# A change to a kernel

A Trainium2 kernel in raw Bass. Each change is traced through the code before it is run; then its result is given, and at the end why.

## The inputs

From the reference program:

~~~python
kernel_name = 'mk_xattn_ffn_d1_seqx_r8_f7d8eb'
~~~

The reference program's inputs, by name, type and shape:

~~~text
x: float32 [32, 56, 128]
ctx_1024: float32 [32, 1500, 128]
mask_BxSxS2_bf1: bool [32, 56, 1500]
L0_xattn_Wk: float32 [128, 128]
L0_xattn_bk: float32 [128]
L0_xattn_Wq: float32 [128, 128]
L0_xattn_bq: float32 [128]
L0_xattn_Wv: float32 [128, 128]
L0_xattn_bv: float32 [128]
L0_xattn_Wo: float32 [128, 128]
L0_xattn_bo: float32 [128]
L0_ffn_gate_w: float32 [128, 8]
L0_ffn_gate_b: float32 [8]
L0_ffn_w1: float32 [8, 128, 512]
L0_ffn_b1: float32 [8, 512]
L0_ffn_w2: float32 [8, 512, 128]
L0_ffn_b2: float32 [8, 128]
~~~

## The kernel

This version passes the check below. Parts that the changes do not touch are left out, as marked.

~~~python
from contextlib import ExitStack
import numpy as np
import concourse.bass as bass
from concourse import mybir
B, S, S2, D = 32, 56, 1500, 128
H, HD = 16, 8
E, FF, TOP_K = 8, 512, 2
CAP = int(1.25 * B * S / E)
FULL, REST, STACK = 2, 32, 4
SLOTS = 128 * FULL + REST
RESTS = E // STACK
HIDS = STACK + 1
PAD = 64
PAIRS = B // 2
GP = 2
GROUPS = PAIRS // GP
GT = GP * 2 * PAD
UNITS = 2 * PAIRS
KEYS = S + 1
HP = H // 2
SLAB, SLABS = 32, 4
SH = SLAB // HD
VW = 2 * (HD + 1)
FC = FF // 128
WEIGHT, TOKEN, LOWER, MEAN, RSTD = D, D + E, D + E + 1, D + E + 2, D + E + 3
REC = D + E + 4
SINGLE = PAIRS - 5
ROUTED = [(0, 1)] + [(n, 2) for n in range(1, SINGLE, 2)] + [(n, 1) for n in range(SINGLE, PAIRS)]
ROUTE_OF = {first + i: r for r, (first, size) in enumerate(ROUTED) for i in range(size)}
LAST_OF = {first + size - 1: r for r, (first, size) in enumerate(ROUTED)}
RANKS_IN = {5: 0} | {last + 4: r for last, r in LAST_OF.items() if 0 < last <= SINGLE}
ZR, ZC = 3, 512
N_DST = TOP_K * PAIRS * 128
FAR = 8192.0
GONE = -1.0e30
CHUNKS = [(0, 8), (8, 5), (13, 3)]
KQ = 4
KCH = 25
N_KCH = S2 // KQ // KCH
WARM_START, WARM_SCATTER, WARM_LANDING = 11, 4, 5
CB_BEFORE, CB_VALID, CB_CAUSAL, CB_BASE, CB_ONE = 128, 256, 384, 384 + S, 384 + S + GP * E
CB = CB_ONE + 128
WQK_LAST, WQK_HEAD, WQK_EXPERT, WQK_TOKEN = 2 * D + 3, 2 * D + 3 + E, 2 * D + 3 + E + SH, 2 * D + 3 + 2 * E + SH
WQK_ROW, WQK_OWN = WQK_TOKEN + PAIRS, WQK_TOKEN + PAIRS + RESTS
WQK = WQK_OWN + RESTS * STACK
OUT = D + E
WVO_GB, WVO_BO = 2 * D + E, 2 * D + E + GP * E
WVO = WVO_BO + D
WG_GATE, WG_CENTRE, WG_BO = D, D + E, 2 * D + E
WG = WG_BO + 1
SCALE = float(1.0 / np.sqrt(np.float32(HD)))
# ... lines 52 to 73 left out
PLACE = bank_order()
def wait(eng, sem, value):
    if value <= 0:
        return
    eng.wait_ge(sem, value)
def hold(eng, passed):
    eng.sem_inc(passed, 1)
def build(nc, x, x_t, ctx_t, ctx, mask, wqk, wvo, wg, consts_b, w1, b1, w2, b2, out):
    f32, bf16, i32, u8 = mybir.dt.float32, mybir.dt.bfloat16, mybir.dt.int32, mybir.dt.uint8
    ALU, ACT, X = mybir.AluOpType, mybir.ActivationFunctionType, mybir.AxisListType.X
    add, sub, mult = ALU.add, ALU.subtract, ALU.mult
    with ExitStack() as stack:
        def sb(name, shape, dt=f32):
            return stack.enter_context(nc.sbuf_tensor(name, shape, dt))
        def sem(name):
            return stack.enter_context(nc.semaphore(name))
        def dram(name, shape, dt=f32):
            return nc.dram_tensor(name, shape, dt, kind="Internal").ap()
# ... lines 92 to 97 left out
        ident_b, before, valid = cb[:, 0:128], cb[:, CB_BEFORE:CB_BEFORE + 128], cb[:, CB_VALID:CB_VALID + 128]
# ... lines 99 to 117 left out
        b2_s = sb("b2_s", [128, E, D])
# ... lines 119 to 150 left out
        shares = sb("shares", [128, TOP_K, PAIRS, E])
        taken = sb("taken", [128, PAIRS, E], bf16)
        earlier = sb("earlier", [128, PAIRS, E], bf16)
        over = sb("over", [128, PAIRS, E])
        slot_e = sb("slot_e", [128, PAIRS, E])
        slot_k = sb("slot_k", [128, TOP_K, PAIRS, E])
        slot_i = sb("slot_i", [128, TOP_K, PAIRS], i32)
        w1_s = sb("w1_s", [128, E, FF])
        w2_s = sb("w2_s", [128, E, FC, D])
        xg = sb("xg", [128, E, FULL, REC])
        xr = sb("xr", [128, RESTS, REC])
        xgT = sb("xgT", [128, E, SLOTS])
        hid = [sb(f"hid{i}", [128, FC, SLOTS]) for i in range(HIDS)]
        b2w = sb("b2w", [128, FULL, D])
        ow = [sb(f"ow{i}", [128, FULL, D]) for i in range(2)]
        dst_i = [sb(f"dst_i{i}", [128, FULL], i32) for i in range(2)]
        upper = sb("upper", [128, FULL])
        b2_rest = sb("b2_rest", [128, RESTS, D])
        rest_own, rest_upper = sb("rest_own", [128, RESTS, STACK]), sb("rest_upper", [128, RESTS])
        rest_w, rest_i = sb("rest_w", [128, RESTS]), sb("rest_i", [128, RESTS], i32)
        rest_b2w, rest_ow = sb("rest_b2w", [128, RESTS, D]), sb("rest_ow", [128, RESTS, D])
        zeros, empty = sb("zeros", [128, ZC]), sb("empty", [128, ZR, REC])
        chosen = sb("chosen", [128, TOP_K, PAIRS, D])
        keys_c = chosen[:].rearrange("p k n d -> p (k n) d")[:, 0:KCH, :]
        score_p = stack.enter_context(nc.psum_tensor("score_p", [128, SLABS, 512], f32))
        bank = [score_p[:, i, :] for i in range(SLABS)]
        bank += [stack.enter_context(nc.psum_tensor(f"bank{i}", [128, 512], f32)) for i in range(SLABS, 8)]
        named = dict(zip("EFGH", bank[0:SLABS])) | {b: t[:, :] for b, t in zip("ABCD", bank[4:8])}
        score_v = score_p[:, :, 0:SH * KEYS].rearrange("q i (h k) -> q i h k", k=KEYS)
        x_in = [sem(f"x_in{i}") for i in range(3)]
        ctx_in = [sem(f"ctx_in{i}") for i in range(3)]
# ... lines 182 to 209 left out
        xg_in = [sem(f"xg_in{e}") for e in range(E)]
        xgn_d, xrn_d = sem("xgn_d"), sem("xrn_d")
        xgT_d, xgT_ev, up_d, hid_a, hid_v = (sem(n) for n in ("xgT_d", "xgT_ev", "up_d", "hid_a", "hid_v"))
        down_d, b2w_d, upper_d, dst_d, ow_d = (sem(n) for n in ("down_d", "b2w_d", "upper_d", "dst_d", "ow_d"))
        xr_in, xrT_d, xrT_ev, rest_step, rest_set, rest_down_d, rest_ow_d, b2_rest_in = (
            sem(n) for n in ("xr_in", "xrT_d", "xrT_ev", "rest_step", "rest_set", "rest_down_d", "rest_ow_d", "b2_rest_in"))
        comb_out = [sem(f"comb_out{i}") for i in range(2)]
# ... lines 217 to 224 left out
        def at(kind, t):
            return named[PLACE[kind, t][0]]
        def wait_filled(eng, kind, t):
            b, i = PLACE[kind, t]
            eng.wait_ge(filled[b], i + 1)
        def wait_emptied(eng, kind, t):
            b, i = PLACE[kind, t]
            eng.wait_ge(emptied[b], i + 1)
        def emptied_by(kind, t):
            return emptied[PLACE[kind, t][0]]
        def tile_in(sems, t):
            return sems[min(t, 2)]
        def x_tile_in(t):
            return x_in[0 if t == 0 else 1 if t < 3 else 2]
        def down(e, t):
            if e == E - 1:
                return bank[(4, 5)[t]][:, 0:D]
            return bank[6 + e % 2][:, D * t:D * (t + 1)]
        def rest_places():
            return [(e // STACK, e % STACK, e) for e in range(E)]
        def down_rest(k):
            return bank[(4, 7)[k]][:, 0:D]
        def load_upper(eng, c):
            n, size = CHUNKS[c]
            eng.dma_start(chosen[:, 1, n:n + size], choice_v[:, 1, n:n + size]).then_inc(upper_in[c], 16)
        def store(eng, c):
            n, size = CHUNKS[c]
            eng.wait_ge(out_d, c + 1)
            eng.dma_start(out[:, n:n + size, :], x2[:, n:n + size, 0:D]).then_inc(out_out, 16)
        @block.sync
        def _(sp):
            sp.dma_start(xs[:, 0:GP, :], x[:, 0:GP, :]).then_inc(x_in[0], 16)
            sp.dma_start(ctxT[:, 0:2 * GP], ctx_t[:, 0:2 * GP]).then_inc(ctx_in[0], 16)
            sp.dma_start(xs[:, GP:3 * GP, :], x[:, GP:3 * GP, :]).then_inc(x_in[1], 16)
            sp.dma_start(ctxT[:, 2 * GP:4 * GP], ctx_t[:, 2 * GP:4 * GP]).then_inc(ctx_in[1], 16)
            sp.dma_start(xs[:, 3 * GP:, :], x[:, 3 * GP:, :]).then_inc(x_in[2], 16)
            sp.dma_start(ctxT[:, 4 * GP:], ctx_t[:, 4 * GP:]).then_inc(ctx_in[2], 16)
# ... lines 262 to 267 left out
            for k in range(TOP_K):
                sp.dma_start(choice_d[N_DST // TOP_K * k:N_DST // TOP_K * (k + 1)].rearrange("(p b n) d -> p b (n d)", p=128, n=ZC // D),
                             zeros[:].unsqueeze(1).broadcast_to([128, PAIRS * D // ZC, ZC])).then_inc(choices_cleared, 16)
            sp.dma_start(b1_s[:], b1).then_inc(wb_in, 16)
            sp.dma_start(b2_s[:], b2.partition_broadcast(128).rearrange("p (e d) -> p e d", e=E)).then_inc(wb_in, 16)
            for k, c, e in rest_places():
                sp.dma_start(b2_rest[REST * c:REST * (c + 1), k, :], b2[D * e:D * (e + 1)].partition_broadcast(REST))\
# ... lines 275 to 278 left out
            for e in range(E):
                if e == 1:
                    sp.wait_ge(xg_in[0], 16)
                sp.dma_start(xg[:, e], slots_d[SLOTS * e:SLOTS * e + 128 * FULL].rearrange("(t p) r -> p t r", p=128))\
                    .then_inc(xg_in[e], 16)
                if e == 0:
                    sp.dma_start(xr[:, 1], slots_d.rearrange("(k c s) r -> k c s r", c=STACK, s=SLOTS)[1, :, 128 * FULL:])\
                        .then_inc(xr_more, 16)
            sp.wait_ge(comb_out[0], 16 * FULL * 4)
            sp.wait_ge(comb_out[1], 16 * FULL * 3)
            sp.wait_ge(comb_rest, 16 * 2)
            sp.dma_start(chosen[:, 0], choice_v[:, 0]).then_inc(lower_in, 16)
            sp.wait_ge(comb_out[1], 16 * FULL * 4)
            for c in range(len(CHUNKS)):
                load_upper(sp, c)
# ... lines 294 to 298 left out
        def _(pool):
# ... lines 300 to 311 left out
            def keep(tiles):
                n = tiles.stop - tiles.start
                gp.tensor_copy(mf[:, tiles, :], m8[:, tiles, :]).then_inc(mf_d, 1)
                pool.wait_ge(mf_d, 1 if tiles.start == 0 else 2)
                gp.tensor_tensor(mc[:, tiles, :], mf[:, tiles, :], causal.unsqueeze(1).broadcast_to([128, n, S]), mult)\
                    .then_inc(mask_d, 1)
            def power1(t):
                pairs = slice(GP * t, GP * (t + 1))
                pool.wait_ge(ve1_d, t + 1)
                gp.tensor_tensor(rs1[:, pairs], ve1[:, pairs], minus_half[:], ALU.pow).then_inc(rs1_d, 1)
            def normalise(t):
                pairs = slice(GP * t, GP * (t + 1))
                power1(t)
                pool.wait_ge(rs1_d, t + 1)
                pool.wait_ge(minus_d, t)
                gp.tensor_tensor(nb1[:, pairs], minus1[:, pairs], rs1[:, pairs], mult).then_inc(nb_d, 1)
                pool.wait_ge(nb_d, t)
                hold(pool, passed["pool"])
                for n in range(GP * t, GP * (t + 1)):
                    gp.tensor_scalar(xn[:, n, :], xs[:, n, :], rs1[:, n:n + 1], nb1[:, n:n + 1], mult, add).then_inc(xn_g, 1)
            def means():
                pool.wait_ge(flag_done, 1)
                flag = pool.value_load(all_gone[0:1, 0:1], min_val=0, max_val=1)
                with pool.If(flag > 0):
                    gp.memset(key_sum[:], 0.0).then_inc(slow_step, 1)
                    quarters = ctx.rearrange("b (w c k) d -> (b w) c k d", w=KQ, k=KCH)
                    with pool.Fori(0, N_KCH) as c:
# ... lines 339 to 342 left out
                        with pool.Fori(0, KCH) as k:
                            pool.wait_ge(slow_step, c * KCH + k + 1)
                            gp.tensor_tensor(key_sum[:], key_sum[:], keys_c[:, k, :], add).then_inc(slow_step, 1)
                    pool.wait_ge(slow_step, N_KCH * KCH + 1)
                    pool.dma_start(sums_d, key_sum[:]).then_inc(slow_dma, 16)
# ... lines 348 to 350 left out
                    for w in range(KQ):
                        gp.tensor_tensor(mean[:], mean[:], quarter[:, w, :], add).then_inc(slow_step, 1)
                        pool.wait_ge(slow_step, N_KCH * KCH + 2 + w)
                    gp.tensor_scalar(mean[:], mean[:], 1.0 / S2, None, mult).then_inc(slow_step, 1)
                    pool.wait_ge(slow_step, N_KCH * KCH + 2 + KQ)
                pool.sem_inc(mean_done, 1)
            def power2(n):
                pool.wait_ge(mv2_d, n + 1)
                gp.tensor_scalar(ve2[:, n:n + 1], x2[:, n, RSTD:RSTD + 1], 1e-5, None, add).then_inc(ve2_d, 1)
                pool.wait_ge(ve2_d, n + 1)
                gp.tensor_tensor(x2[:, n, RSTD:RSTD + 1], ve2[:, n:n + 1], minus_half[:, 0:1], ALU.pow).then_inc(rs2_d, 1)
            def weigh(r):
                first, size = ROUTED[r]
                tiles = slice(first, first + size)
                pool.wait_ge(onehot_d, r + 1)
                pool.wait_ge(ratio_d, first + size)
                pool.wait_ge(first_d, r + 1)
                gp.tensor_tensor(weight[:, 1, tiles], weight[:, 0, tiles], ratio[:, tiles], mult).then_inc(weigh_step, 1)
                pool.wait_ge(weigh_step, 2 * r + 1)
                gp.tensor_tensor(shares[:, :, tiles], onehot[:, :, tiles],
                                 weight[:, :, tiles].unsqueeze(3).broadcast_to([128, TOP_K, size, E]), mult).then_inc(weigh_step, 1)
                pool.wait_ge(weigh_step, 2 * r + 2)
                gp.tensor_tensor(x2[:, tiles, WEIGHT:WEIGHT + E], shares[:, 0, tiles], shares[:, 1, tiles], add).then_inc(weigh_d, 1)
            def count(r):
                first, size = ROUTED[r]
                pool.wait_ge(taken_d, r + 1)
                for n in range(first, first + size):
                    pool.wait_ge(earlier_d, n + 1)
                    gp.tensor_tensor(earlier[:, n + 1, :], earlier[:, n, :], taken[:, n, :], add).then_inc(earlier_d, 1)
            def scatter(n, k):
                r = ROUTE_OF[n]
# ... lines 382 to 394 left out
            def add_bo(t):
                gp.tensor_tensor(x2[:, GP * t:GP * (t + 1), 0:D], xs[:, GP * t:GP * (t + 1), :],
                                 bo_s.unsqueeze(1).broadcast_to([128, GP, D]), add).then_inc(xbo_d, 1)
            power1(0)
            pool.wait_ge(mask_in, 16)
# ... lines 400 to 403 left out
            pool.wait_ge(zeros_done, 1)
            gp.memset(empty[:, :, TOKEN], FAR).then_inc(empties_done, 1)
            pool.wait_ge(wqk_in, 16)
            gp.tensor_copy(x2[:, :, TOKEN], token).then_inc(token_d, 1)
            means()
            normalise(2)
# ... lines 410 to 446 left out
            pool.sem_inc(sent, 2)
            for n in range(SINGLE + 3, PAIRS):
                for k in range(TOP_K):
                    scatter(n, k)
                    pool.sem_inc(sent, 1)
            def scatter_results(rows, where, sem):
                hold(pool, passed["pool"])
                gp.indirect_dma_start(out=choice_d, out_offset=bass.IndirectOffsetOnAxis(ap=where, axis=0), in_=rows,
                                      in_offset=None, bounds_check=N_DST - 1, oob_is_err=False).then_inc(sem, 16)
            def send(e, i):
                if e == 0:
                    pool.wait_ge(choices_cleared, 16 * TOP_K)
                pool.wait_ge(dst_d, e + 1)
                for t in range(FULL):
                    pool.wait_ge(ow_d, FULL * e + t + 1)
                    scatter_results(ow[i][:, t, :], dst_i[i][:, t:t + 1], comb_out[i])
            def send_rest(k, done):
                pool.wait_ge(rest_set, 1)
                pool.wait_ge(rest_ow_d, done)
                scatter_results(rest_ow[:, k, :], rest_i[:, k:k + 1], comb_rest)
            for e in range(E - 1):
                send(e, e % 2)
                if e == STACK:
                    send_rest(0, 1)
            send_rest(1, 2)
            send(E - 1, (E - 1) % 2)
        @block.scalar
        def _(act):
            sc = nc.scalar
            act.dma_start(wqk_s[:], wqk).then_inc(wqk_in, 16)
            act.dma_start(m8[:], mask).then_inc(mask_in, 16)
# ... lines 478 to 482 left out
            def empty_queries(t):
                wait_filled(act, "q", t)
                wait(act, score_d, GP * (t - 1))
                sc.activation(queries[t % 2][:], at("q", t)[:, 0:GT], ACT.Identity, bias=bqs[:], scale=SCALE)\
                    .then_inc(emptied_by("q", t), 1)
            def copy_keys(t, first, size):
                for h in range(SH):
                    last = sc.activation(head_keys[t % 2][:, h, PAD * first:PAD * (first + size)]
                                         .rearrange("p (b k) -> p b k", k=PAD)[:, :, 0:S],
                                         at("k", t)[:, S * first:S * (first + size)].rearrange("p (b k) -> p b k", k=S),
                                         ACT.Identity, bias=bk_head[:, h:h + 1], scale=head_of[:, h:h + 1])
                return last
            def empty_keys(t):
                wait_filled(act, "k", t)
                wait(act, score_d, GP * (t - 1))
                copy_keys(t, 0, 2 * GP).then_inc(emptied_by("k", t), 1)
            def empty_norm(t):
                wait_filled(act, "norm", t)
                sc.activation(xnT[t % 2][:], at("norm", t)[:, 0:GT], ACT.Copy).then_inc(emptied_by("norm", t), 1)
            def copy_values(t, bank_part):
                projected = bank_part.rearrange("k (p h two d) -> k p h two d", p=GP, two=2, d=HD)
                for j in range(2):
                    for to in range(2):
                        last = sc.activation(vals[t % 2][PAD * to:PAD * (to + 1), j:2 * GP:2, :,
                                                         (HD + 1) * to:(HD + 1) * to + HD],
                                             projected[PAD * j:PAD * (j + 1), :, :, to, :], ACT.Copy)
                return last
            def empty_v(t):
                wait_filled(act, "v", t)
                wait_filled(act, "mix", GP * (t - 1) - 1)
                copy_values(t, at("v", t)[:, 0:GT]).then_inc(emptied_by("v", t), 1)
            def empty_y(n):
                wait_filled(act, "y", n)
                if n >= 2:
                    wait_filled(act, "out", n - 2)
                sc.activation(yT[:, 128 * (n % GP):128 * (n % GP + 1)], at("y", n)[:, 0:128], ACT.Identity, bias=bv_s)\
                    .then_inc(emptied_by("y", n), 1)
            def exponential(n):
                if not 0 <= n < PAIRS:
                    return
                for i, half in enumerate(("left", "right")):
                    wait_filled(act, half, n)
                    if n >= 2:
                        wait_filled(act, "mix", n - 2)
                    sc.activation(probsT[n % GP][:, 4 * i:4 * i + 4, :].rearrange("a h q -> a (h q)"), at(half, n), ACT.Exp)\
                        .then_inc(emptied_by(half, n), 1)
            def ratios(n):
                act.wait_ge(top_d, n + 1)
                sc.activation(ratio[:, n:n + 1], top[:, n, 0:1], ACT.Exp, bias=top[:, n, 1:2], scale=-1.0).then_inc(ratio_d, 1)
            def dens(r):
                first, size = ROUTED[r]
                act.wait_ge(ratio_d, first + size)
                sc.activation(den[:, first:first + size], ratio[:, first:first + size], ACT.Copy, bias=1.0).then_inc(den_d, 1)
# ... lines 536 to 606 left out
            def empty_rest(k):
                act.wait_ge(xrT_d, k + 1)
                part = bank[6][:, 0:128] if k == 0 else bank[5][:, 2 * 128:3 * 128]
                sc.activation(xgT[:, STACK * k:STACK * (k + 1), 128 * FULL:SLOTS], part.rearrange("d (e r) -> d e r", r=REST), ACT.Copy)\
                    .then_inc(xrT_ev, 1)
            def expert(e, i):
                act.wait_ge(xgT_d, e + 1)
                if e == 1:
                    empty_rest(1)
                sc.activation(xgT[:, e, 0:128 * FULL], bank[4 + i][:, 0:128 * FULL], ACT.Copy).then_inc(xgT_ev, 1)
                if e == 0:
                    empty_rest(0)
                for f in (0, 2):
                    act.wait_ge(up_d, FC * e + f + 1)
                    part = slice(0, 128 * FULL if e == E - 1 else SLOTS)
                    sc.activation(hid[e % HIDS][:, f, part], bank[f][:, part], ACT.Relu, bias=b1_s[:, e, f:f + 1]).then_inc(hid_a, 1)
                    if e == E - 2:
                        sc.activation(hid[(E - 1) % HIDS][:, f, 128 * FULL:SLOTS], bank[f][:, SLOTS:SLOTS + REST], ACT.Relu,
                                      bias=b1_s[:, E - 1, f:f + 1]).then_inc(hid_ra, 1)
# ... lines 626 to 630 left out
        def _(dve):
            ve = nc.vector
            def moments(t):
                dve.wait_ge(x_tile_in(t), 16)
                for n in range(GP * t, GP * (t + 1)):
                    ve.bn_stats(stat1[:, n, :], xs[:, n, :]).then_inc(stat1_d, 1)
            def spread(t):
                dve.wait_ge(stat1_d, GP * (t + 1))
                hold(dve, passed["dve"])
                for n in range(GP * t, GP * (t + 1)):
                    ve.bn_aggr(mv1[:, n, :], stat1[:, n, :]).then_inc(mv1_d, 1)
                dve.wait_ge(mv1_d, GP * (t + 1))
                pairs = slice(GP * t, GP * (t + 1))
                ve.tensor_scalar(ve1[:, pairs], mv1[:, pairs, 1], 1e-5, None, add).then_inc(ve1_d, 1)
                if t > 0:
                    ve.tensor_scalar(minus1[:, pairs], mv1[:, pairs, 0], -1.0, None, mult).then_inc(minus_d, 1)
            def statistics1(t):
                moments(t)
                spread(t)
            def normalise(t):
                dve.wait_ge(rs1_d, t + 1)
                hold(dve, passed["dve"])
                for n in range(GP * t, GP * (t + 1)):
                    ve.tensor_scalar(xn[:, n, :], xs[:, n, :], mv1[:, n, 0:1], rs1[:, n:n + 1], sub, mult).then_inc(xn_v, 1)
            def any_kept(tiles, step):
                dve.wait_ge(mask_d, step + 1)
                ve.reduce_max(some[:, tiles], mc[:, tiles, :], X).then_inc(some_d, 1)
            def flag():
                wait_filled(dve, "kept", 0)
                ve.reduce_sum(rows_kept[:], at("kept", 0)[0:1, 0:PAIRS], X).then_inc(emptied_by("kept", 0), 1)
                wait_emptied(dve, "kept", 0)
                ve.tensor_scalar(all_gone[:], rows_kept[:], B * S - 0.5, None, ALU.is_lt).then_inc(flag_done, 1)
            def maxima(n):
                largest = row_max[:, n % GP, :].rearrange("q (i h) -> q i h", h=SH)
                dve.wait_ge(score_d, n + 1)
                ve.reduce_max(largest, score_v, X).then_inc(max_d, 1)
            def subtract(n):
                p = n % GP
                largest = row_max[:, p, :].rearrange("q (i h) -> q i h", h=SH)
                if n >= 2:
                    wait_filled(dve, "left", n - 2)
                    wait_filled(dve, "right", n - 2)
                dve.wait_ge(max_d, n + 1)
                ve.tensor_tensor(probs[p][:].rearrange("q (i h) k -> q i h k", h=SH)[:, :, :, 0:KEYS], score_v,
                                 largest.unsqueeze(3).broadcast_to([128, SLABS, SH, KEYS]), sub).then_inc(sub_d, 1)
            def divide(n):
                p = n % GP
                wait_filled(dve, "mix", n)
                heads = at("mix", n)[:, 0:HP * VW].rearrange("q (h d) -> q h d", d=HD + 1)
                ve.reciprocal(rden[:, p, :], heads[:, :, HD]).then_inc(rden_d, 1)
                dve.wait_ge(rden_d, n + 1)
                if n >= 2:
                    wait_filled(dve, "y", n - 2)
                ve.tensor_tensor(y[:, p, :].rearrange("q (h d) -> q h d", d=HD), heads[:, :, 0:HD],
                                 rden[:, p, :].unsqueeze(2).broadcast_to([128, H, HD]), mult).then_inc(emptied_by("mix", n), 1)
            def residual(n):
                dve.wait_ge(xbo_d, n // GP + 1)
                dve.wait_ge(gate_x_d, 1)
                wait_filled(dve, "out", n)
                ve.tensor_tensor(x2[:, n, 0:OUT], x2[:, n, 0:OUT], at("out", n)[:, 0:OUT], add).then_inc(emptied_by("out", n), 1)
                wait_emptied(dve, "out", n)
                ve.bn_stats(stat2[:, n, :], x2[:, n, 0:D]).then_inc(stat2_d, 1)
                dve.wait_ge(stat2_d, n + 1)
                ve.bn_aggr(x2[:, n, MEAN:RSTD + 1], stat2[:, n, :]).then_inc(mv2_d, 1)
# ... lines 695 to 713 left out
            def slots(r):
# ... lines 715 to 723 left out
                ve.tensor_tensor(slot_k[:, :, tiles], onehot[:, :, tiles],
                                 slot_e[:, tiles].unsqueeze(1).broadcast_to([128, TOP_K, size, E]), mult).then_inc(place, 1)
                dve.wait_ge(place, 2 * r + 2)
                with nc.allow_low_precision(reason="slots are whole numbers, summed in float32"):
                    ve.reduce_sum(slot_i[:, :, tiles], slot_k[:, :, tiles], X).then_inc(slot_d, 1)
            def weigh_first(r):
                first, size = ROUTED[r]
                dve.wait_ge(den_d, r + 1)
                ve.reciprocal(weight[:, 0, first:first + size], den[:, first:first + size]).then_inc(first_d, 1)
            def weigh_late(n):
                r, i = ROUTE_OF[n], n - SINGLE
                weigh_first(r)
                dve.wait_ge(onehot_d, r + 1)
                hold(dve, passed["dve"])
                ve.scalar_tensor_tensor(late[:, i, :], onehot[:, 1, n, :], ratio[:, n:n + 1], onehot[:, 0, n, :], mult, add)\
                    .then_inc(late_step, 1)
                dve.wait_ge(late_step, i + 1)
                dve.wait_ge(first_d, r + 1)
                hold(dve, passed["dve"])
                ve.tensor_scalar(x2[:, n, WEIGHT:WEIGHT + E], late[:, i, :], weight[:, 0, n:n + 1], None, mult).then_inc(late_d, 1)
            def empty_norm(t):
                wait_filled(dve, "norm", t)
                ve.tensor_copy(xnT[t % 2][:], at("norm", t)[:, 0:GT]).then_inc(emptied_by("norm", t), 1)
            def gates_of_x():
                wait_filled(dve, "gate_t", 0)
                ve.tensor_copy(x2[:, :, D:OUT].rearrange("q (c i) e -> q i c e", c=SLABS),
                               at("gate_t", 0).rearrange("q (i c e) -> q i c e", i=4, c=SLABS)[:, :, :, 0:E])\
                    .then_inc(emptied_by("gate_t", 0), 1)
                wait_emptied(dve, "gate_t", 0)
                dve.sem_inc(gate_x_d, 1)
# ... lines 754 to 766 left out
            dve.wait_ge(wqk_in, 16)
            ve.tensor_scalar(bk_head[:], head_of, bk_s, None, mult).then_inc(bk_head_done, 1)
            ve.tensor_scalar(bqs[:], wqk_s[:, 2 * D:2 * D + 1], SCALE, None, mult).then_inc(bqs_done, 1)
            normalise(0)
            moments(1)
            empty_norm(0)
            any_kept(slice(0, GP), 0)
            ve.tensor_scalar(bias[:, 0:GP, 0:S], mc[:, 0:GP, :], -1.0, -GONE, add, mult).then_inc(bias_done, 1)
            dve.wait_ge(some_d, 1)
            ve.tensor_scalar(bias[:, 0:GP, S], some[:, 0:GP], GONE, None, mult).then_inc(bias_done, 1)
            wait_filled(dve, "q", 0)
            dve.wait_ge(bqs_done, 1)
            hold(dve, passed["dve"])
            ve.tensor_scalar(queries[0][:], at("q", 0)[:, 0:GT], SCALE, bqs[:], mult, add).then_inc(emptied_by("q", 0), 1)
            spread(1)
            maxima(0)
            subtract(0)
            any_kept(slice(GP, PAIRS), 1)
            dve.wait_ge(some_d, 2)
            ve.tensor_scalar(bias[:, GP:, S], some[:, GP:], GONE, None, mult).then_inc(bias_gone, 1)
            flag()
            maxima(1)
# ... lines 789 to 847 left out
            def set_rest():
                dve.wait_ge(b2_rest_in, 16 * E)
                for k in range(RESTS):
                    first = WEIGHT + STACK * k
                    ve.tensor_tensor(rest_own[:, k, :], xr[:, k, first:first + STACK], own_expert[:, k, :], mult)\
                        .then_inc(rest_step, 1)
                ve.tensor_tensor(rest_upper[:], xr[:, :, LOWER], row_expert, ALU.is_lt).then_inc(rest_step, 1)
                dve.wait_ge(rest_step, RESTS + 1)
                ve.reduce_sum(rest_w[:], rest_own[:], X).then_inc(rest_step, 1)
# ... lines 857 to 861 left out
            def normalise_slots(e):
                dve.wait_ge(xg_in[e], 16)
                hold(dve, passed["dve"])
                for t in range(FULL):
                    ve.tensor_scalar(xg[:, e, t, 0:D], xg[:, e, t, 0:D], xg[:, e, t, MEAN:MEAN + 1], xg[:, e, t, RSTD:RSTD + 1],
                                     sub, mult).then_inc(xgn_d, 1)
            def normalise_rest(k):
                dve.wait_ge(xr_in if k == 0 else xr_more, 16)
                hold(dve, passed["dve"])
                ve.tensor_scalar(xr[:, k, 0:D], xr[:, k, 0:D], xr[:, k, MEAN:MEAN + 1], xr[:, k, RSTD:RSTD + 1],
                                 sub, mult).then_inc(xrn_d, 1)
            def weigh_rest(k, done):
                dve.wait_ge(rest_down_d, done)
                dve.wait_ge(rest_step, RESTS + 3)
                ve.scalar_tensor_tensor(rest_ow[:, k, :], down_rest(k), rest_w[:, k:k + 1], rest_b2w[:, k, :], mult, add).then_inc(rest_ow_d, 1)
            def expert(e, i):
                if e + 1 < E:
                    normalise_slots(e + 1)
                if e == 0:
                    normalise_rest(1)
                for f in (1, 3):
                    dve.wait_ge(up_d, FC * e + f + 1)
                    part = slice(0, 128 * FULL if e == E - 1 else SLOTS)
                    ve.tensor_scalar(hid[e % HIDS][:, f, part], bank[f][:, part], b1_s[:, e, f:f + 1], 0.0, add, ALU.max)\
                        .then_inc(hid_v, 1)
                    if e == E - 2:
                        ve.tensor_scalar(hid[(E - 1) % HIDS][:, f, 128 * FULL:SLOTS], bank[f][:, SLOTS:SLOTS + REST],
                                         b1_s[:, E - 1, f:f + 1], 0.0, add, ALU.max).then_inc(hid_rv, 1)
                dve.wait_ge(xg_in[e], 16)
                wait(dve, comb_out[i], 16 * FULL * (e // 2))
                ve.tensor_scalar(upper[:], xg[:, e, :, LOWER], e - 0.5, float(PAIRS * 128), ALU.is_lt, mult)\
                    .then_inc(upper_d, 1)
                dve.wait_ge(upper_d, e + 1)
                ve.tensor_tensor(dst_i[i][:], upper[:], xg[:, e, :, TOKEN], add).then_inc(dst_d, 1)
                wait(dve, ow_d, FULL * e)
                ve.tensor_tensor(b2w[:], b2_s[:, e, :].unsqueeze(1).broadcast_to([128, FULL, D]),
                                 xg[:, e, :, WEIGHT + e].unsqueeze(2).broadcast_to([128, FULL, D]), mult).then_inc(b2w_d, 1)
                dve.wait_ge(b2w_d, e + 1)
                if e == STACK:
                    weigh_rest(0, 1)
                for t in range(FULL):
                    dve.wait_ge(down_d, FULL * e + (t + 1 if e == E - 1 else FULL))
                    ve.scalar_tensor_tensor(ow[i][:, t, :], down(e, t), xg[:, e, t, WEIGHT + e:WEIGHT + e + 1], b2w[:, t, :],
                                            mult, add).then_inc(ow_d, 1)
            normalise_slots(0)
            normalise_rest(0)
            dve.wait_ge(wb_in, 32)
            for e in range(E):
                expert(e, e % 2)
                if e == 0:
                    set_rest()
                if e == E - 2:
                    weigh_rest(1, 2)
            dve.wait_ge(lower_in, 16)
            for c, (n, size) in enumerate(CHUNKS):
                tiles = x2[:, n:n + size, 0:D]
                ve.tensor_tensor(tiles, tiles, chosen[:, 0, n:n + size, :], add).then_inc(lower_add, 1)
            for c, (n, size) in enumerate(CHUNKS):
                dve.wait_ge(upper_in[c], 16)
                dve.wait_ge(lower_add, c + 1)
                tiles = x2[:, n:n + size, 0:D]
                ve.tensor_tensor(tiles, tiles, chosen[:, 1, n:n + size, :], add).then_inc(out_d, 1)
        @block.tensor
        def _(pe):
            mm, tr = nc.tensor.matmul, nc.tensor.transpose
            def take(kind, t):
                b, i = PLACE[kind, t]
                wait(pe, emptied[b], i)
                return named[b]
            def fills(kind, t):
                return filled[PLACE[kind, t][0]]
            def keep_warm(n, to=bank[0]):
                for _ in range(n):
                    mm(to, warm[:, 0:128], warm[:], start=True, stop=True)
            def norm(t):
                if t == 0:
                    pe.wait_ge(xn_v, GP)
                else:
                    pe.wait_ge(xn_g, GP * t)
                to = take("norm", t)
                for p in range(GP):
                    last = tr(to[:, 128 * p:128 * (p + 1)], xn[:, GP * t + p, :], ident[:])
                last.then_inc(fills("norm", t), 1)
            def project_queries(t):
                wait_emptied(pe, "norm", t)
                mm(take("q", t)[:, 0:GT], wqk_s[:, 0:D], xnT[t % 2][:], start=True, stop=True).then_inc(fills("q", t), 1)
            def project_keys(t):
                pe.wait_ge(tile_in(ctx_in, t), 16)
                mm(take("k", t)[:, 0:2 * GP * S], wqk_s[:, D:2 * D], ctxT[:, 2 * GP * t:2 * GP * (t + 1), 0:S],
                   start=True, stop=True).then_inc(fills("k", t), 1)
            def values(t):
                wait_emptied(pe, "mean", 0)
                to = take("v", t)
                for p in range(GP):
                    n = GP * t + p
                    last = mm(to[:, D * p:D * (p + 1)], ctxT[:, 2 * n:2 * n + 2].rearrange("c j k -> c (j k)"),
                              wvo_s[:, 0:D], start=True, stop=True)
                last.then_inc(fills("v", t), 1)
            def first_values():
                pe.wait_ge(wvo_in, 16)
                wait_emptied(pe, "mean", 0)
                to = take("v", 0)
                for n in range(2 * GP):
                    last = mm(to[:, D * n:D * (n + 1)], ctxT[:, 2 * n:2 * n + 2].rearrange("c j k -> c (j k)"),
                              wvo_s[:, 0:D], start=True, stop=True)
                last.then_inc(fills("v", 0), 1)
            def scores(n):
# ... lines 969 to 975 left out
                if n == GP:
                    pe.wait_ge(bias_late, 1)
                    pe.wait_ge(bias_gone, 1)
                wait(pe, sub_d, n)
                for i in range(SLABS):
                    mm(score_v[:, i], ident_b, bias[:, n, 0:KEYS].unsqueeze(1).broadcast_to([128, SH, KEYS]),
                       start=True, stop=False, skip_group_check=True)
                if n == 0 or n == 1:
                    wait_emptied(pe, "k" if n else "q", 0)
                elif n % GP == 0:
                    wait_emptied(pe, "k", t)
# ... lines 987 to 997 left out
            def transpose_probs(n):
                p = n % GP
                if n == 0:
                    pe.wait_ge(probs_clear, GP)
                pe.wait_ge(sub_d, n + 1)
                for i, half in enumerate(("left", "right")):
                    to = take(half, n)
                    for h in range(4):
                        hp = 4 * i + h
                        last = tr(to[:, 128 * h:128 * (h + 1)], probs[p][:, 2 * hp:2 * hp + 2, :].rearrange("q h k -> q (h k)"),
                                  ident[:])
                    last.then_inc(fills(half, n), 1)
            def mix(n):
# ... lines 1011 to 1015 left out
                else:
                    wait_emptied(pe, "v", 0 if t == 1 else t)
                to = take("mix", n)
                for hp in range(HP):
# ... lines 1020 to 1024 left out
            def turn_y(n):
                wait_emptied(pe, "mix", n)
                tr(take("y", n)[:, 0:128], y[:, n % GP, :], ident[:]).then_inc(fills("y", n), 1)
            def output(n):
                if n == 0:
                    wait_emptied(pe, "gate_w", 0)
                wait_emptied(pe, "y", n)
                mm(take("out", n)[:, 0:OUT], yT[:, 128 * (n % GP):128 * (n % GP + 1)], wvo_s[:, D:D + OUT],
                   start=True, stop=True).then_inc(fills("out", n), 1)
# ... lines 1034 to 1047 left out
            def gates_centred():
                pe.wait_ge(wg_in, 16)
                mm(take("gates", 0)[:, 0:E], wg_s[:, WG_CENTRE:WG_CENTRE + D], wg_s[:, WG_GATE:WG_GATE + E], start=True, stop=True)\
                    .then_inc(fills("gates", 0), 1)
            def gates_folded():
                wait_emptied(pe, "gates", 0)
                to = take("gate_w", 0)
                mm(to[:, 0:E], wg_s[:, 0:D], gate_c[:, 0:E], start=True, stop=True, skip_group_check=True)
                for c in range(SLABS):
                    last = mm(to[SLAB * c:SLAB * (c + 1), E:E + 1], gate_c[:], wg_s[:, WG_BO:WG_BO + 1], start=True, stop=True,
                              skip_group_check=True)
                last.then_inc(fills("gate_w", 0), 1)
            def gates_times_x():
                pe.wait_ge(xT_in, 16)
                to = take("gate_x", 0)
                for c in range(SLABS):
                    last = mm(to[SLAB * c:SLAB * (c + 1), :], gate_c[:], xT[:, 512 * c:512 * (c + 1)], start=True, stop=True,
                              skip_group_check=True)
                last.then_inc(fills("gate_x", 0), 1)
            def gates_of_x():
                wait_emptied(pe, "gate_x", 0)
                to = take("gate_t", 0)
                for i in range(4):
                    last = tr(to[:, 128 * i:128 * (i + 1)], gate_xT[:, 128 * i:128 * (i + 1)], ident[:])
                last.then_inc(fills("gate_t", 0), 1)
# ... lines 1073 to 1154 left out
            def transpose_slots(e, i):
                pe.wait_ge(xgn_d, FULL * (e + 1))
                wait(pe, xgT_ev, e - 1)
                if e == STACK + 2:
                    pe.wait_ge(rest_ow_d, 1)
                for t in range(FULL):
                    last = tr(bank[4 + i][:, 128 * t:128 * (t + 1)], xg[:, e, t, 0:D], ident[:])
                last.then_inc(xgT_d, 1)
            def transpose_rest(k):
                pe.wait_ge(xrn_d, k + 1)
                part = bank[6][:, 0:128] if k == 0 else bank[5][:, 2 * 128:3 * 128]
                tr(part, xr[:, k, 0:D], ident[:]).then_inc(xrT_d, 1)
            def rest(k, experts):
                for f in range(FC):
                    if experts.stop == E:
                        relu_done(E - 2, f)
                        pe.wait_ge(hid_rv if f % 2 else hid_ra, 1 + f // 2)
                    for c, e in enumerate(experts):
                        last = mm(down_rest(k)[REST * c:REST * (c + 1), :], hid[e % HIDS][:, f, 128 * FULL:SLOTS],
                                  w2_s[:, e, f, :], start=(f == 0), stop=(f == FC - 1), skip_group_check=True)
                last.then_inc(rest_down_d, 1)
            def relu_done(e, f):
                pe.wait_ge(hid_v if f % 2 else hid_a, 2 * e + 1 + f // 2)
            def expert(e, i):
                if e == 0:
                    pe.wait_ge(w1_in, 16)
                    pe.wait_ge(xrT_ev, 1)
                if e == STACK:
                    pe.wait_ge(xrT_ev, 2)
                pe.wait_ge(xgT_ev, e + 1)
                wait(pe, hid_a, 2 * e)
                wait(pe, hid_v, 2 * e)
                if e == E - 1:
                    pe.wait_ge(hid_ra, 2)
                    pe.wait_ge(hid_rv, 2)
                for f in range(FC):
                    part = slice(0, 128 * FULL if e == E - 1 else SLOTS)
                    last = mm(bank[f][:, part], w1_s[:, e, 128 * f:128 * (f + 1)], xgT[:, e, part], start=True, stop=True)
                    if e == E - 2:
                        last = mm(bank[f][:, SLOTS:SLOTS + REST], w1_s[:, E - 1, 128 * f:128 * (f + 1)],
                                  xgT[:, E - 1, 128 * FULL:SLOTS], start=True, stop=True, skip_group_check=True)
                    last.then_inc(up_d, 1)
                if e == 0:
                    transpose_rest(1)
                if e + 1 < E:
                    transpose_slots(e + 1, 1 - i)
                if e == STACK:
                    rest(0, range(STACK))
                if e == 0:
                    pe.wait_ge(w2_in, 16)
                wait(pe, ow_d, FULL * (e - 1))
                if e < E - 1:
                    for f in range(FC):
                        relu_done(e, f)
                        for t in range(FULL):
                            last = mm(down(e, t), hid[e % HIDS][:, f, 128 * t:128 * (t + 1)], w2_s[:, e, f, :],
                                      start=(f == 0 and t == 0), stop=(f == FC - 1), skip_group_check=True)
                            if f == FC - 1:
                                last.then_inc(down_d, 1)
                    if e == E - 2:
                        pe.wait_ge(ow_d, FULL * e)
                        rest(1, range(STACK, E))
                else:
                    for t in range(FULL):
                        for f in range(FC):
                            if t == 0:
                                relu_done(e, f)
                            last = mm(down(e, t), hid[e % HIDS][:, f, 128 * t:128 * (t + 1)], w2_s[:, e, f, :],
                                      start=(f == 0), stop=(f == FC - 1))
                        last.then_inc(down_d, 1)
            for i in range(TOP_K * 3):
                pe.wait_ge(sent, i + 1)
                keep_warm(WARM_SCATTER, named["A"])
            pe.wait_ge(disp_out, 16 * TOP_K * PAIRS)
            keep_warm(WARM_LANDING)
            transpose_slots(0, 0)
            transpose_rest(0)
            for e in range(E):
                expert(e, e % 2)
def kernel(x, ctx_1024, mask_BxSxS2_bf1, L0_xattn_Wk, L0_xattn_bk, L0_xattn_Wq, L0_xattn_bq, L0_xattn_Wv,
           L0_xattn_bv, L0_xattn_Wo, L0_xattn_bo, L0_ffn_gate_w, L0_ffn_gate_b, L0_ffn_w1, L0_ffn_b1,
           L0_ffn_w2, L0_ffn_b2):
    import concourse.bacc as bacc
    from concourse.bass_utils import run_bass_kernel_spmd
    def by_pair(a):
        a = np.asarray(a)
        padded = np.zeros((B, PAD, a.shape[2]), a.dtype)
        padded[:, 0:S] = a
        return padded.reshape(PAIRS, 2, PAD, a.shape[2]).transpose(1, 2, 0, 3).reshape(2 * PAD, PAIRS, a.shape[2])
# ... lines 1244 to 1249 left out
    wqk = np.concatenate([np.asarray(L0_xattn_Wq), np.asarray(L0_xattn_Wk), np.asarray(L0_xattn_bq)[:, None],
# ... lines 1251 to 1255 left out
                          np.tile(p // REST == np.arange(STACK)[None, :], (1, RESTS))], 1).astype(np.float32)
    wvo = np.concatenate([np.asarray(L0_xattn_Wv), np.asarray(L0_xattn_Wo), np.zeros((128, E)),
                          np.broadcast_to(np.tile(np.asarray(L0_ffn_gate_b), GP), (128, GP * E)),
# ... lines 1259 to 1261 left out
    consts_b = np.concatenate([p == c, (c > p) & row_ok, (c >= 0) & row_ok, np.arange(S)[None, :] <= p % PAD,
                               np.broadcast_to(np.tile(base, GP), (128, GP * E)), np.ones((128, 128))], 1)\
# ... lines 1264 to 1274 left out
    for name, a in arrays.items():
        a = np.ascontiguousarray(a)
        feed[f"{name}_in"] = a
        ins.append(nc.dram_tensor(f"{name}_in", a.shape, mybir.dt.from_np(a.dtype), kind="ExternalInput").ap())
    out = nc.dram_tensor("out", (128, PAIRS, D), mybir.dt.float32, kind="ExternalOutput").ap()
# ... lines 1280 to 1283 left out
~~~

## The check

Each version is built for the chip and then run in the instruction-level simulator with its race detector on. The run must end, and the outputs must be finite and agree with the reference within bounds. A version can fail by a data race, a semaphore race, a deadlock, NaN or inf, wrong values, a read of memory that it has not written, or a refusal by the build. The simulator fills memory that was never written with NaN and refuses most reads of bytes that still belong to an earlier tile.

## Change 1, to the kernel above

~~~diff
--- before.py
+++ after.py
@@ -163,7 +163,7 @@
         hid = [sb(f"hid{i}", [128, FC, SLOTS]) for i in range(HIDS)]
         b2w = sb("b2w", [128, FULL, D])
         ow = [sb(f"ow{i}", [128, FULL, D]) for i in range(2)]
-        dst_i = [sb(f"dst_i{i}", [128, FULL], i32) for i in range(2)]
+        dst_i = [sb(f"dst_i{i}", [128, FULL], i32) for i in range(3)]
         upper = sb("upper", [128, FULL])
         b2_rest = sb("b2_rest", [128, RESTS, D])
         rest_own, rest_upper = sb("rest_own", [128, RESTS, STACK]), sb("rest_upper", [128, RESTS])
@@ -237,13 +237,13 @@
         def x_tile_in(t):
             return x_in[0 if t == 0 else 1 if t < 3 else 2]
         def down(e, t):
-            if e == E - 1:
-                return bank[(4, 5)[t]][:, 0:D]
+            if e >= E - 2:
+                return bank[((6, 7), (4, 5))[e - E + 2][t]][:, 0:D]
             return bank[6 + e % 2][:, D * t:D * (t + 1)]
         def rest_places():
             return [(e // STACK, e % STACK, e) for e in range(E)]
         def down_rest(k):
-            return bank[(4, 7)[k]][:, 0:D]
+            return bank[(4, 5)[k]][:, 0:D]
         def load_upper(eng, c):
             n, size = CHUNKS[c]
             eng.dma_start(chosen[:, 1, n:n + size], choice_v[:, 1, n:n + size]).then_inc(upper_in[c], 16)
@@ -459,7 +459,7 @@
                 pool.wait_ge(dst_d, e + 1)
                 for t in range(FULL):
                     pool.wait_ge(ow_d, FULL * e + t + 1)
-                    scatter_results(ow[i][:, t, :], dst_i[i][:, t:t + 1], comb_out[i])
+                    scatter_results(ow[i][:, t, :], dst_i[2 if e == E - 1 else i][:, t:t + 1], comb_out[i])
             def send_rest(k, done):
                 pool.wait_ge(rest_set, 1)
                 pool.wait_ge(rest_ow_d, done)
@@ -874,9 +874,21 @@
                 dve.wait_ge(rest_down_d, done)
                 dve.wait_ge(rest_step, RESTS + 3)
                 ve.scalar_tensor_tensor(rest_ow[:, k, :], down_rest(k), rest_w[:, k:k + 1], rest_b2w[:, k, :], mult, add).then_inc(rest_ow_d, 1)
+            def places(e, i):
+                dve.wait_ge(xg_in[e], 16)
+                ve.tensor_scalar(upper[:], xg[:, e, :, LOWER], e - 0.5, float(PAIRS * 128), ALU.is_lt, mult)\
+                    .then_inc(upper_d, 1)
+                dve.wait_ge(upper_d, e + 1)
+                ve.tensor_tensor(dst_i[i][:], upper[:], xg[:, e, :, TOKEN], add).then_inc(dst_d, 1)
+                wait(dve, ow_d, FULL * e)
+                ve.tensor_tensor(b2w[:], b2_s[:, e, :].unsqueeze(1).broadcast_to([128, FULL, D]),
+                                 xg[:, e, :, WEIGHT + e].unsqueeze(2).broadcast_to([128, FULL, D]), mult).then_inc(b2w_d, 1)
+                dve.wait_ge(b2w_d, e + 1)
             def expert(e, i):
                 if e + 1 < E:
                     normalise_slots(e + 1)
+                else:
+                    places(e, 2)
                 if e == 0:
                     normalise_rest(1)
                 for f in (1, 3):
@@ -887,20 +899,15 @@
                     if e == E - 2:
                         ve.tensor_scalar(hid[(E - 1) % HIDS][:, f, 128 * FULL:SLOTS], bank[f][:, SLOTS:SLOTS + REST],
                                          b1_s[:, E - 1, f:f + 1], 0.0, add, ALU.max).then_inc(hid_rv, 1)
-                dve.wait_ge(xg_in[e], 16)
-                wait(dve, comb_out[i], 16 * FULL * (e // 2))
-                ve.tensor_scalar(upper[:], xg[:, e, :, LOWER], e - 0.5, float(PAIRS * 128), ALU.is_lt, mult)\
-                    .then_inc(upper_d, 1)
-                dve.wait_ge(upper_d, e + 1)
-                ve.tensor_tensor(dst_i[i][:], upper[:], xg[:, e, :, TOKEN], add).then_inc(dst_d, 1)
-                wait(dve, ow_d, FULL * e)
-                ve.tensor_tensor(b2w[:], b2_s[:, e, :].unsqueeze(1).broadcast_to([128, FULL, D]),
-                                 xg[:, e, :, WEIGHT + e].unsqueeze(2).broadcast_to([128, FULL, D]), mult).then_inc(b2w_d, 1)
-                dve.wait_ge(b2w_d, e + 1)
+                if e < E - 1:
+                    wait(dve, comb_out[i], 16 * FULL * (e // 2))
+                    places(e, i)
+                else:
+                    wait(dve, comb_out[i], 16 * FULL * (e // 2))
                 if e == STACK:
                     weigh_rest(0, 1)
                 for t in range(FULL):
-                    dve.wait_ge(down_d, FULL * e + (t + 1 if e == E - 1 else FULL))
+                    dve.wait_ge(down_d, FULL * e + (t + 1 if e >= E - 2 else FULL))
                     ve.scalar_tensor_tensor(ow[i][:, t, :], down(e, t), xg[:, e, t, WEIGHT + e:WEIGHT + e + 1], b2w[:, t, :],
                                             mult, add).then_inc(ow_d, 1)
             normalise_slots(0)
@@ -1203,7 +1210,7 @@
                 if e == 0:
                     pe.wait_ge(w2_in, 16)
                 wait(pe, ow_d, FULL * (e - 1))
-                if e < E - 1:
+                if e < E - 2:
                     for f in range(FC):
                         relu_done(e, f)
                         for t in range(FULL):
@@ -1211,17 +1218,22 @@
                                       start=(f == 0 and t == 0), stop=(f == FC - 1), skip_group_check=True)
                             if f == FC - 1:
                                 last.then_inc(down_d, 1)
-                    if e == E - 2:
-                        pe.wait_ge(ow_d, FULL * e)
-                        rest(1, range(STACK, E))
                 else:
                     for t in range(FULL):
+                        if t == 1:
+                            if e == E - 2:
+                                pe.wait_ge(ow_d, FULL * e)
+                            else:
+                                pe.wait_ge(rest_ow_d, 2)
                         for f in range(FC):
                             if t == 0:
                                 relu_done(e, f)
                             last = mm(down(e, t), hid[e % HIDS][:, f, 128 * t:128 * (t + 1)], w2_s[:, e, f, :],
                                       start=(f == 0), stop=(f == FC - 1))
                         last.then_inc(down_d, 1)
+                if e == E - 2:
+                    pe.wait_ge(xgT_ev, E)
+                    rest(1, range(STACK, E))
             for i in range(TOP_K * 3):
                 pe.wait_ge(sent, i + 1)
                 keep_warm(WARM_SCATTER, named["A"])
~~~

### Trace

1. The diff, hunk by hunk.
- `dst_i` grows from 2 to 3 int32 buffers of [128, 2], 8 more bytes per partition.
- `down(e, t)`: e=6 now uses banks 6 and 7, e=7 still uses banks 4 and 5. `down_rest(1)` moves from bank 7 to bank 5.
- Pool `send`: e=7 takes its indices from `dst_i[2]`, still incrementing `comb_out[1]`.
- DVE: new `places(e, i)` holds the upper, dst and b2w work. For e=7 it runs first in the expert; for e<7 it stays after the relus. The `comb_out` wait is kept in both arms.
- DVE: `down_d` wait is now per t for e=6 as well.
- PE: the f-outer loop covers e<6, and t-outer covers e=6 and 7, with waits before t=1: `ow_d` 12 at e=6, `rest_ow_d` 2 at e=7.
- PE: `rest(1, ...)` now waits `xgT_ev` 8 instead of `ow_d` 12.

2. Bank 6 at e=6, t=0. Its last user is down(4), whose readers are the ow operations numbered 9 and 10. Before the loop, `wait(pe, ow_d, FULL * (e - 1))` is 10. All five experts 0..4 have been read, so bank 6 is free.

3. Bank 7 at e=6, t=1. Its last user is down(5), read by ow operations 11 and 12. `pe.wait_ge(ow_d, FULL * e)` is 12 and stands before any t=1 matmul. Does it hang? DVE needs `down_d` 12 for expert 5, and PE incremented that at the end of e=5. PE's own t=0 loop waits for DVE relus of expert 6, which follow expert 5's ow operations in DVE order. No cycle.

4. Does DVE read a bank while PE writes it at e=6? DVE reads bank 6 at `down_d` 12+0+1=13, while PE may be writing bank 7. At 14 DVE reads bank 7 while PE writes bank 5 for rest. The Trainium skill's PSUM page makes different banks safe. The earlier experts, e<6, have both halves in one bank, but their wait is still `FULL`, that is 2e+2, so both halves are complete.

5. Does the `down_d` count agree? Experts 0..5 give 12. At e=6 `last.then_inc(down_d, 1)` runs once after each t: 13, 14. At e=7: 15, 16. DVE waits 13, 14, 15, 16. Starts: `start=(f == 0)` per t, each half now in a bank of its own, so one start does not clear the other's partial sum.

6. Bank 5 for rest(1). `transpose_slots(7, 1)` writes bank 5 inside e=6, after `xgT_ev` 5 and, by the expert's own wait, after 7, so expert 5's copy is out. ACT's `expert(7, 1)` reads bank 5 and increments `xgT_ev` to 8. PE waits `xgT_ev` E = 8 before rest. Can ACT reach that copy? It needs `xgT_d` 8, already given, and must first finish its relus for e=6, which need only `up_d` up to 28 and `hid_ra`'s banks; all were issued earlier. No cycle, and no read of bank 5 remains when rest writes it. The other early use, columns 256:384 from `transpose_rest(1)`, was copied before `xrT_ev` 2, which PE took at e=4.

7. rest(1) itself: hid[4], hid[0], hid[1], hid[2] columns 256:288. `relu_done(E - 2, f)` and the `hid_rv`/`hid_ra` wait are unchanged. Four groups with start lie in four different quadrants of bank 5, each with its own zero region. The later relus of expert 7 write hid[2] only at columns 0:256, disjoint from 256:288.

8. Reader of rest(1): DVE `weigh_rest(1, 2)` runs after expert(6), waits `rest_down_d` 2, reads bank 5 through `down_rest(1)` and makes `rest_ow_d` 2. PE meanwhile goes on to e=7: up matmuls write banks 0..3, after `hid_a`, `hid_v` 14 and `hid_ra`, `hid_rv` 2. down(7,0) goes to bank 4. Bank 4's last users: down_rest(0), guarded by `rest_ow_d` 1 before slot-6 transposes, then those transposes, copied by `xgT_ev` 7. So bank 4 is free. down(7,1) goes to bank 5 after `pe.wait_ge(rest_ow_d, 2)`, which orders it behind the DVE read. Can that wait hang? weigh_rest(1) needs rest_down_d 2, set_rest's steps and what expert 6 on DVE waits for, `down_d` 14 and 96 on `comb_out[0]` among them, all independent of e=7 on PE.

9. `down(e, t)` at e=7: DVE waits 15 and reads bank 4 while PE fills bank 5. Separate banks.

10. places(7, 2) on DVE. `upper` was read by expert 6's dst add. The wait `b2w_d` 7 in places(6) follows that add on the strictly FIFO engine, so it has finished before the new write. Then `upper_d` reaches 8, waited as e+1. `b2w` is rewritten after `wait(dve, ow_d, 14)`; expert 6's two ow operations have been issued already and finish on their own, so no reader of the old b2w is left. `b2w_d` 8 is waited before expert 7's ow operations.

11. `xg[:, 7]` is read at WEIGHT, LOWER and TOKEN, after `dve.wait_ge(xg_in[e], 16)`. normalise_slots(7) writes only columns 0:D. Nothing overlaps.

12. `dst_i[2]`: who writes it? Only places(7, 2), with `dst_d` 8. Pool waits `dst_d` e+1 = 8 before the scatter that reads it. `dst_i[1]` for expert 5 may still be read by its scatter while places(7) runs, but places(7) does not touch it. For e<7 the `comb_out` wait still precedes `places(e, i)`: at e=6 it is 16·2·3=96 on `comb_out[0]`, covering experts 0, 2, 4.

13. ow[1] at e=7: the else arm keeps `wait(dve, comb_out[i], 16 * FULL * (e // 2))`, 96 on `comb_out[1]`, covering experts 1, 3, 5. Can a send(7) increment meet it early? send(7) needs `ow_d` 15, produced only after this wait. SP's wait for 96 has the same protection.

14. Pool order: send(6), send_rest(1, 2), send(7). `rest_ow_d` 2 comes before `ow_d` 15 in DVE's queue, and DVE's wait for 96 needs only send(5), earlier in Pool. No cycle.

15. Hid reuse at e=6 with t outermost: t=1 rereads hid[1] without new relu waits, but t=0 took all four. The next writer of hid[1] would be expert 11, which does not exist. `hold` calls and semaphore names elsewhere are unchanged; DVE operand kinds are those used before, and only places moved. The lines of set_rest left out are not altered.

16. Weighing: no fault was met. The riskiest new access is rest(1) and then down(7,1) sharing bank 5 with the slot-7 transposes; `pe.wait_ge(xgT_ev, E)` and `pe.wait_ge(rest_ow_d, 2)` close it. The early index write is closed by its own buffer and by `ow_d` 14. The forecast is a pass.

Verdict before the run: it passes the check (chance of passing: 93 in 100).

### Result

The version passed the check.

## Why change 1 passed

A near version failed with a data race:

~~~text
PsumBankConflict: PSUM bank conflict (core 0): DVE READ(bank6) and the earlier PE WRITE(bank6) both use PSUM bank 6, partitions 0-31, and nothing orders them: the earlier instruction is PE instruction #888 and engine DVE is only synchronized with PE instructions through #884.
Prior Instruction I-3355 :  PE Matmult out=[dt.float32@bank6_set+128:[[512, 128], [1, 128]]] in=[dt.float32@w2_s_set+3456:[[4096, 128], [1, 128]], dt.float32@hid1_set+992:[[1152, 128], [1, 128]]] start_tensor_calc=False stop_tensor_calc=True tile_size=(128, 128) tile_position=(0, 0)  update:S[down_d]++1
[cut]
~~~

From that version to this one:

~~~diff
--- before.py
+++ after.py
@@ -238,11 +238,11 @@
             return x_in[0 if t == 0 else 1 if t < 3 else 2]
         def down(e, t):
-            if e == E - 1:
-                return bank[(4, 5)[t]][:, 0:D]
+            if e >= E - 2:
+                return bank[((6, 7), (4, 5))[e - E + 2][t]][:, 0:D]
             return bank[6 + e % 2][:, D * t:D * (t + 1)]
         def rest_places():
             return [(e // STACK, e % STACK, e) for e in range(E)]
         def down_rest(k):
-            return bank[(4, 7)[k]][:, 0:D]
+            return bank[(4, 5)[k]][:, 0:D]
         def load_upper(eng, c):
             n, size = CHUNKS[c]
@@ -1221,4 +1221,9 @@
                 else:
                     for t in range(FULL):
+                        if t == 1:
+                            if e == E - 2:
+                                pe.wait_ge(ow_d, FULL * e)
+                            else:
+                                pe.wait_ge(rest_ow_d, 2)
                         for f in range(FC):
                             if t == 0:
@@ -1228,5 +1233,5 @@
                         last.then_inc(down_d, 1)
                 if e == E - 2:
-                    pe.wait_ge(ow_d, FULL * e)
+                    pe.wait_ge(xgT_ev, E)
                     rest(1, range(STACK, E))
             for i in range(TOP_K * 3):
~~~

The change lets DVE start on expert 6 after half its down products: the wait becomes `t + 1 if e >= E - 2 else FULL`, so `down_d` 13 releases the read of t=0 while PE still writes t=1. With nothing ordering that read and those writes, this is safe only if the halves lie in different banks. The line `return bank[((6, 7), (4, 5))[e - E + 2][t]][:, 0:D]` gives expert 6 banks 6 and 7.

The near version kept both halves in bank 6. Its message names the t=1, f=3 product: `bank6_set+128`, `hid1_set+992` (3·288+128) and `w2_s_set+3456` (6·512+3·128). PE #888 is four instructions past #884, likely the last t=0 product, so the DVE read is likely the t=0 `scalar_tensor_tensor`. Columns do not overlap; the bank does. The message states that rule, and the Trainium skill's PSUM page says two engines collide per bank and quadrant whatever the columns.

Moving the half to bank 7 makes `pe.wait_ge(ow_d, FULL * e)` (12) cover expert 5's reads. Moving `down_rest(1)` to bank 5 needs `pe.wait_ge(xgT_ev, E)` (8) before it; `pe.wait_ge(rest_ow_d, 2)` stands after it, ahead of expert 7's t=1.

On a chip. No chip run of this version is shown, and a pass in the simulator leaves that open.

The trace in hindsight. The forecast was right. Step 4 decided it: bank 6 is read at `down_d` 13 while PE writes bank 7; steps 2 and 3 free those banks, steps 6 and 8 handle bank 5. Step 16 ranked bank 5 as riskiest, while the near run failed on bank 6, which step 4 had closed. Step 6 has two wrong numbers. "after `xgT_ev` 5": `wait(pe, xgT_ev, e - 1)` with e=7 asks for 6, and the expert's own wait for 7 still covers it. "need only `up_d` up to 28": ACT takes f = 0 and 2, so its largest is 4·6+2+1 = 27. Neither alters the outcome. Step 16 also credits `ow_d` 14 with closing the early index write: in `places` the write of `dst_i` stands before `wait(dve, ow_d, FULL * e)`, so that wait guards only `b2w`, and the index write is closed by its own buffer alone. The pass settles the hang doubts in steps 3, 6, 8 and 14 for the simulator only. Step 15 leaves the hidden `set_rest` lines aside as unaltered.

To carry over. When a consumer's wait is relaxed from a whole group to its first part, check that the parts still being written lie in other PSUM banks, not merely other columns. Then check each bank newly used against its last reader.
